# A change to a kernel

A Trainium2 kernel in Tile. Each change is traced through the code before it is run; then its result is given, and at the end why.

## The reference

~~~python
import numpy as np
import jax
import jax.numpy as jnp
def _softmax(x, axis=-1):
    return jax.nn.softmax(x, axis=axis)
def _gelu(x):
    return jax.nn.gelu(x, approximate=True)
def _silu(x):
    return jax.nn.silu(x)
def _sigmoid(x):
    return jax.nn.sigmoid(x)
def _layernorm(x, axis=-1, eps=1e-05):
    m = jnp.mean(x, axis=axis, keepdims=True)
    v = jnp.var(x, axis=axis, keepdims=True)
    return (x - m) / jnp.sqrt(v + eps)
def _scatter_add(tgt, idx, src, axis=0):
    return tgt.at[idx].add(src)
def _segment_sum(src, seg, n):
    return jax.ops.segment_sum(src, seg, n)
kernel_name = 'mk_seq_preln_d1_jaxref_r4_56402a'
def setup_inputs(seed: int=0):
    np.random.seed(seed)
    _w = jnp.asarray
    def _L0_attn_setup():
        import jax, jax.numpy as jnp
        import numpy as np
        EMBED_DIM = 512
        NUM_HEADS = 32
        HEAD_DIM = EMBED_DIM // NUM_HEADS
        BATCH = 2
        SEQ_LEN = 512
        key = jax.random.key(seed)
        ks = jax.random.split(key, 5)
        scale = 1.0 / np.sqrt(EMBED_DIM)
        x = jax.random.normal(ks[0], (BATCH, SEQ_LEN, EMBED_DIM), dtype=jnp.float32)
        Wq = jax.random.normal(ks[1], (EMBED_DIM, EMBED_DIM), dtype=jnp.float32) * scale
        Wk = jax.random.normal(ks[2], (EMBED_DIM, EMBED_DIM), dtype=jnp.float32) * scale
        Wv = jax.random.normal(ks[3], (EMBED_DIM, EMBED_DIM), dtype=jnp.float32) * scale
        Wo = jax.random.normal(ks[4], (EMBED_DIM, EMBED_DIM), dtype=jnp.float32) * scale
        return {'x': x, 'Wq': Wq, 'Wk': Wk, 'Wv': Wv, 'Wo': Wo}
    _L0_attn_in = _L0_attn_setup()
    def _L0_ffn_setup():
        import jax, jax.numpy as jnp
        import numpy as np
        HIDDEN = 512
        INTER = 1376
        LUT_SIZE = 16
        def _ghost_linear(x, idx, lut):
            w = lut[idx]
            return jnp.einsum('bsh,oh->bso', x, w)
        key = jax.random.key(seed)
        k_x, k_lut, k_g, k_u, k_d = jax.random.split(key, 5)
        x = jax.random.normal(k_x, (2, 1024, HIDDEN), dtype=jnp.float32)
        lut = jax.random.normal(k_lut, (LUT_SIZE,), dtype=jnp.float32) * 0.02
        gate_idx = jax.random.randint(k_g, (INTER, HIDDEN), 0, LUT_SIZE, dtype=jnp.int32)
        up_idx = jax.random.randint(k_u, (INTER, HIDDEN), 0, LUT_SIZE, dtype=jnp.int32)
        down_idx = jax.random.randint(k_d, (HIDDEN, INTER), 0, LUT_SIZE, dtype=jnp.int32)
        return {'x': x, 'lut': lut, 'gate_idx': gate_idx, 'up_idx': up_idx, 'down_idx': down_idx}
    _L0_ffn_in = _L0_ffn_setup()
    _d = {'L0_attn_x': _L0_attn_in['x'], 'L0_attn_Wq': _L0_attn_in['Wq'], 'L0_attn_Wk': _L0_attn_in['Wk'], 'L0_attn_Wv': _L0_attn_in['Wv'], 'L0_attn_Wo': _L0_attn_in['Wo'], 'L0_ffn_lut': _L0_ffn_in['lut'], 'L0_ffn_gate_idx': _L0_ffn_in['gate_idx'], 'L0_ffn_up_idx': _L0_ffn_in['up_idx'], 'L0_ffn_down_idx': _L0_ffn_in['down_idx']}
    _x0 = _d['L0_attn_x']
    _d['L0_attn_x'] = jax.random.normal(jax.random.fold_in(jax.random.key(seed), 1), (2, 2048, 512), dtype=_x0.dtype)
    del _x0
    return _d
def reference(L0_attn_x, L0_attn_Wq, L0_attn_Wk, L0_attn_Wv, L0_attn_Wo, L0_ffn_lut, L0_ffn_gate_idx, L0_ffn_up_idx, L0_ffn_down_idx):
    def _L0_attn_ref(x, Wq, Wk, Wv, Wo):
        import jax, jax.numpy as jnp
        import numpy as np
        EMBED_DIM = 512
        NUM_HEADS = 32
        HEAD_DIM = EMBED_DIM // NUM_HEADS
        BATCH = 2
        SEQ_LEN = 512
        q = jnp.einsum('bse,ef->bsf', x, Wq)
        k = jnp.einsum('bse,ef->bsf', x, Wk)
        v = jnp.einsum('bse,ef->bsf', x, Wv)
        qT = jnp.swapaxes(q, 1, 2)
        kT = jnp.swapaxes(k, 1, 2)
        vT = jnp.swapaxes(v, 1, 2)
        attn_scores = jnp.einsum('bes,bfs->bef', qT, kT) / np.sqrt(HEAD_DIM)
        attn_weights = jax.nn.softmax(attn_scores, axis=-1)
        attn_output = jnp.einsum('bef,bfs->bes', attn_weights, vT)
        attn_output = jnp.swapaxes(attn_output, 1, 2)
        return jnp.einsum('bse,ef->bsf', attn_output, Wo)
    def _L0_ffn_ref(x, lut, gate_idx, up_idx, down_idx):
        import jax, jax.numpy as jnp
        import numpy as np
        HIDDEN = 512
        INTER = 1376
        LUT_SIZE = 16
        def _ghost_linear(x, idx, lut):
            w = lut[idx]
            return jnp.einsum('bsh,oh->bso', x, w)
        gate = _ghost_linear(x, gate_idx, lut)
        up = _ghost_linear(x, up_idx, lut)
        h = jax.nn.silu(gate) * up
        return _ghost_linear(h, down_idx, lut)
    x = L0_attn_x
    x = x + _L0_attn_ref(_layernorm(x, axis=-1), L0_attn_Wq, L0_attn_Wk, L0_attn_Wv, L0_attn_Wo)
    x = x + _L0_ffn_ref(_layernorm(x, axis=-1), L0_ffn_lut, L0_ffn_gate_idx, L0_ffn_up_idx, L0_ffn_down_idx)
    return x
_drawn_inputs = setup_inputs
def setup_inputs(seed=0):
    import zlib
    import numpy as np
    out = dict(_drawn_inputs(seed))
    spreads = {}
    factors = {}
    for name, (base, spread) in spreads.items():
        noise = np.random.default_rng([zlib.crc32(name.encode()), seed]).standard_normal(out[name].shape)
        drawn = base * np.exp(spread * noise) if base else spread * noise
        out[name] = jnp.asarray(drawn.astype(out[name].dtype))
    for name, factor in factors.items():
        out[name] = (out[name] * factor).astype(out[name].dtype)
    return out
~~~

## The kernel

This version passes the check below. Parts that the changes do not touch are left out, as marked.

~~~python
# ... lines 1 to 4 stand in the diff
from concourse import mybir
from concourse._compat import with_exitstack
from concourse.masks import make_identity
F32 = mybir.dt.float32
BF16 = mybir.dt.bfloat16
I32 = mybir.dt.int32
I16 = mybir.dt.int16
AF = mybir.ActivationFunctionType
ALU = mybir.AluOpType
AX = mybir.AxisListType
ENG = mybir.EngineType
PSUM = bass.MemoryType.PSUM
DRAM = bass.MemoryType.DRAM
P = 128
H = 256
EPS = 1e-5
QK_SCALE = 0.25
@with_exitstack
def tile_attn_ffn(
    ctx: ExitStack,
    tc: tile.TileContext,
    x: bass.AP,
    wq: bass.AP,
    wk: bass.AP,
    wvT: bass.AP,
    wo: bass.AP,
# ... lines 31 to 35 left out
):
    nc = tc.nc
    B, S, E = x.shape
    KB = E // P
    NLUT = lut.shape[1]
    INTER = down_idx.shape[0]
    J = 4
    CH = J * P
    NCH = B * S // CH
    CPB = S // CH
    NBLK = NCH * J
    NPR = NCH // 2
    FT = [(f, min(P, INTER - f)) for f in range(0, INTER, P)]
    NFT = len(FT)
    NPAIR = NFT // 2
    assert E == 512 and NLUT == 16 and S % CH == 0 and NFT == 2 * NPAIR + 1
    assert B == 2 and NCH == 8
    Q = 32
    xr = x.rearrange("b s e -> (b s) e").rearrange("(c p j) e -> c p j e", p=P, j=J)
    outr = out.rearrange("b s e -> (b s) e").rearrange("(c p j) e -> c p j e", p=P, j=J)
    ctx.enter_context(
        tc.manual_schedule(engines={ENG.PE, ENG.Activation, ENG.DVE, ENG.SP})
    )
    const = ctx.enter_context(tc.tile_pool(name="const", bufs=1))
    small = ctx.enter_context(tc.tile_pool(name="small", bufs=3))
    wdp = ctx.enter_context(tc.tile_pool(name="wdp", bufs=1))
    dram = ctx.enter_context(tc.tile_pool(name="dram", bufs=1, space=DRAM))
    ident = const.tile([P, P], F32, tag="ident", name="ident")
    lut_sb = const.tile([P, NLUT], F32, tag="lut", name="lut_sb")
    lut_x = const.tile([P, NLUT // 2], I32, tag="lutx", name="lut_x")
    eps_sb = const.tile([P, 1], F32, tag="eps", name="eps_sb")
    lut_i = lut_sb.bitcast(I32)
    wd = wdp.tile([P, NFT, E], F32, tag="wd", name="wd")
    x1d = dram.tile([NCH, P, J, E], F32, tag="x1d", name="x1d")
    nd = dram.tile([NCH, J, P, E], F32, tag="nd", name="nd")
    hd = dram.tile([NCH, NFT, P, CH], F32, tag="hd", name="hd")
    keep = tc.alloc_tile_pool(name="keep", bufs=1)
# ... lines 73 to 79 stand in the diff
        nc.vector.tensor_tensor(dest, a, b, ALU.subtract)
    def add(dest, a, b):
        nc.vector.tensor_tensor(dest, a, b, ALU.add)
    class Norm:
        def __init__(self, c, name):
            self.name = f"{name}{c}"
            self.rstd = const.tile([P, J], F32, tag=f"rstd_{self.name}", name=f"rstd_{self.name}")
            self.nmr = const.tile([P, J], F32, tag=f"nmr_{self.name}", name=f"nmr_{self.name}")
            self.minus, self.scale = -1.0, 1.0
        def stats(self, j, block):
            if j == 0:
                self.mv = small.tile([P, J, 2], F32, tag="mv", name=f"mv_{self.name}")
                self.r0 = small.tile([P, J], F32, tag="r0", name=f"r0_{self.name}")
                self.q = small.tile([P, J], F32, tag="q", name=f"q_{self.name}")
            st = small.tile([P, 6], F32, tag="st", name=f"st_{self.name}_{j}")
            nc.vector.bn_stats(st, block)
            nc.vector.bn_aggr(self.mv[:, j, :], st)
        def sums(self, j, total, block):
            if j == 0:
                self.mv = small.tile([P, J, 2], F32, tag="mv", name=f"mv_{self.name}")
                self.r0 = small.tile([P, J], F32, tag="r0", name=f"r0_{self.name}")
                self.q = small.tile([P, J], F32, tag="q", name=f"q_{self.name}")
            mean, var = self.mv[:, j, 0:1], self.mv[:, j, 1:2]
            junk = xnp.tile([P, E], BF16, tag="junk", name=f"junk_{self.name}_{j}", bufs=1)
            nc.scalar.mul(mean, total, -1.0 / E)
            nc.scalar.activation(junk, block, AF.Square, bias=mean, accum_out=var)
            self.minus, self.scale = 1.0, 1.0 / E
        def sqrt(self, a, b):
            nc.scalar.activation(self.r0[:, a:b], self.mv[:, a:b, 1], AF.Sqrt, bias=eps_sb, scale=self.scale)
        def rest(self, a, b):
# ... lines 110 to 113 left out
            nc.vector.reciprocal(r0, r0)
            if self.scale != 1.0:
                nc.vector.tensor_scalar_mul(var, var, self.scale)
            stt(q, var, EPS, r0, ALU.add, ALU.mult)
            stt(q, q, -0.5, r0, ALU.mult, ALU.mult)
            stt(rstd, q, 1.5, r0, ALU.add, ALU.mult)
            stt(nmr, mean, self.minus, rstd, ALU.mult, ALU.mult)
        def normed(self, j, block):
            xn = xnp.tile([P, E], F32, tag="xn", name=f"xn_{self.name}_{j}", bufs=4)
            nc.scalar.activation(
                xn, block, AF.Identity, bias=self.nmr[:, j : j + 1],
                scale=self.rstd[:, j : j + 1],
            )
            return xn
    class Job:
        def __init__(self, name, rows, cols, load, dest, after, gate):
            self.name, self.rows, self.cols = name, rows, cols
            self.load, self.dest, self.after, self.gate = load, dest, after, gate
        def fetch(self, queue=nc.gpsimd):
            self.idx = gub.tile([P, 1024], I32, tag="idx", name=f"idx_{self.name}", bufs=2)[
                : self.rows, : self.cols
            ]
            self.load(queue, self.idx)
        def cast(self):
            self.b3 = self.bits("b3", 2)
            nc.scalar.copy(self.b3, self.idx)
        def bits(self, tag, bufs):
            t = gub.tile([P, 1024], I16, tag=tag, name=f"{tag}_{self.name}", bufs=bufs)
            return t[: self.rows, : self.cols]
        def ops(self):
            rows, f, idx, b3 = self.rows, self.cols / 1024, self.idx, self.b3
            vec = nc.vector
            w = self.dest()
# ... lines 147 to 149 left out
            yield 0.2 + 0.54 * f
            vec.tensor_scalar(idx, idx, 31, 31, ALU.logical_shift_left, ALU.arith_shift_right)
            yield 0.1 + 0.55 * f
            vec.tensor_scalar(b3, b3, 8, None, ALU.bitwise_and)
            yield 0.1 + 0.27 * f
            masks = [None, b1, b2, b3]
            def pick(level, at, dest):
                if level == 1:
                    k = at // 2
                    vec.tensor_scalar(
                        dest.bitcast(I32), idx, lut_x[:rows, k : k + 1],
                        lut_i[:rows, at : at + 1], ALU.bitwise_and, ALU.bitwise_xor,
                    )
                    yield 0.2 + 0.55 * f
                    return
                yield from pick(level - 1, at, dest)
                half = 1 << (level - 1)
                t = gub.tile(
                    [P, 1024], F32, tag="pick", name=f"{self.name}_{level}_{at}", bufs=3
                )[:rows, : self.cols]
                yield from pick(level - 1, at + half, t)
                vec.copy_predicated(dest, masks[level - 1], t)
                yield 0.1 + 1.17 * f
            yield from pick(4, 0, w)
            yield from self.after()
    gu = {}
    passed = [0]
    def gu_job(f):
        f0, rows = FT[f]
        n = KB * rows
        def load(queue, idx):
            queue.dma_start(idx[:, :n], gate_idx[:, KB * f0 : KB * f0 + n])
            queue.dma_start(idx[:, n:], up_idx[:, KB * f0 : KB * f0 + n])
        def dest():
            gu[f] = {
                "w": wgu.tile([P, 2, KB, P], F32, tag="w", name=f"w_{f}"),
                "s": wgu.tile([P, 3, 2, P], F32, tag="s", name=f"s_{f}"),
            }
            flat = gu[f]["w"].rearrange("p g k r -> p (g k r)")[:, : 2 * n]
            gu[f]["flat"] = flat
            return flat
        def after():
            flat = gu[f]["flat"].rearrange("p (g k r) -> p g k r", g=2, k=KB)
            a11, a12 = flat[:, 0, 0:2, :], flat[:, 0, 2:4, :]
            a21, a22 = flat[:, 1, 0:2, :], flat[:, 1, 2:4, :]
            s1, s2, s4 = (gu[f]["s"][:, q, :, :rows] for q in range(3))
            for op, d, u, v in (
                (add, s1, a21, a22), (sub, s2, s1, a11), (sub, a21, a11, a21), (sub, s4, a12, s2)
            ):
                op(d, u, v)
                yield 0.42
            gu[f].update(
                {"11": a11, "12": a12, "S3": a21, "22": a22, "S1": s1, "S2": s2, "S4": s4}
            )
        return Job(f"gu{f}", P, 2 * n, load, dest, after, lambda: f < 2 + passed[0])
    def down_job(i):
        f0, rows = FT[2 * i]
        n = 2 if i < NPAIR else 1
        def load(queue, idx):
            queue.dma_start(
                idx.rearrange("p (o e) -> p o e", o=n),
                down_idx[f0 : f0 + n * rows, :].rearrange("(o p) e -> p o e", o=n),
            )
# ... lines 213 to 221 stand in the diff
                yield None
            if i == 0:
                job.cast()
            for k, cost in enumerate(job.ops()):
                yield cost
                if k == 9 and i + 1 < len(jobs):
                    jobs[i + 1].cast()
            if i + 2 < len(jobs):
                jobs[i + 2].fetch()
    lookup = looked_up()
    owed = [0.0]
    def pump(us):
        owed[0] = min(owed[0] + us, 2 * us + 1.0)
        while owed[0] > 0:
            cost = next(lookup, None)
            if cost is None:
                return
            owed[0] -= cost
    xc = [room(f"x{c}", f"x_{c}") for c in range(NCH)]
    for j in range(J):
        nc.sync.dma_start(xc[0][:, j, :], xr[0][:, j, :])
    nc.sync.dma_start(xc[1], xr[1])
    nc.sync.dma_start(lut_sb, lut.to_broadcast([P, NLUT]))
    for c in range(2, 4):
        nc.sync.dma_start(xc[c], xr[c])
    jobs[0].fetch(nc.sync)
    for c in range(4, NCH):
        nc.sync.dma_start(xc[c], xr[c])
    jobs[1].fetch(nc.sync)
    def load_weight(src, tag, name):
        t = room(tag, name)
        nc.sync.dma_start(t, src.rearrange("(k p) f -> p k f", p=P))
        return t
    nc.gpsimd.memset(eps_sb, EPS)
    make_identity(nc, ident)
    nc.scalar.activation(small.tile([P, 1], F32, tag="warm", name="warm"), eps_sb, AF.Sqrt)
    pps = tc.alloc_tile_pool(name="pps", bufs=1, space=PSUM)
    def bank(name):
        return pps.tile([P, E], F32, tag="ps", name=name, bufs=8)
    ln1 = [Norm(c, "a") for c in range(NCH)]
    ln2 = [Norm(c, "f") for c in range(NCH)]
    gp = {}
    STORED = 4
    def gram(c, j):
        b = c // CPB
        if c % CPB == 0 and j == 0:
            gp[b] = [bank(f"gp_{b}_{i}") for i in range(KB)]
        xn = ln1[c].normed(j, xc[c][:, j, :])
        if c >= STORED:
            nc.sync.dma_start(nd[c, j], xn)
        for i in range(KB):
            nc.tensor.matmul(
# ... lines 274 to 279 stand in the diff
        for i in range(KB):
            nc.scalar.copy(gs[b][:, i, i * P :], gp[b][i][:, i * P :])
    def gram_mirror(b):
        g = gs[b]
        for m in range(1, KB):
            ps = bank(f"gt_{b}_{m}")
            for i in range(m):
                nc.tensor.transpose(
                    ps[:, i * P : (i + 1) * P], g[:, i, m * P : (m + 1) * P], ident
                )
            nc.scalar.copy(g[:, m, : m * P], ps[:, : m * P])
    def stats1(c, *js):
        for j in js:
            ln1[c].stats(j, xc[c][:, j, :])
    stats1(0, 0)
    ln1[0].sqrt(0, 1)
    ln1[0].rest(0, 1)
    stats1(0, 1)
    gram(0, 0)
    ln1[0].sqrt(1, 2)
    stats1(0, 2)
    ln1[0].rest(1, 2)
    gram(0, 1)
    stats1(0, 3)
    ln1[0].sqrt(2, 4)
    ln1[0].rest(2, 4)
    gram(0, 2)
    gram(0, 3)
    for a in range(0, J, 2):
        stats1(1, a, a + 1)
# ... lines 310 to 315 stand in the diff
            if c + 1 < NCH and j < 2:
                for i in (2 * j, 2 * j + 1):
                    ln1[c + 1].stats(i, xc[c + 1][:, i, :])
                if j == 1:
                    ln1[c + 1].sqrt(0, J)
            elif c + 1 < NCH and j == 2:
# ... lines 322 to 327 stand in the diff
                nc.vector.tensor_tensor(
                    lut_x, lut_pairs[:, :, 0], lut_pairs[:, :, 1], ALU.bitwise_xor
                )
            if c == CPB and j == 1:
                gram_out(0)
# ... lines 333 to 419 stand in the diff
        m = m_sb[k // (J * CPB)]
        for i in range(KB):
            nc.tensor.matmul(
                ys[k], nTs[k][:, i, :], m[:, i, :], start=(i == 0), stop=(i == KB - 1)
            )
    def added(k):
        c, j = divmod(k, J)
        total = small.tile([P, 1], F32, tag="total", name=f"total_{k}")
        nc.vector.scalar_tensor_tensor(
            block(k), ys[k], 1.0, block(k), ALU.mult, ALU.add, accum_out=total
        )
        ln2[c].sums(j, total, block(k))
        if j == J - 1:
            ln2[c].sqrt(0, J)
            nc.sync.dma_start(x1d[c], xc[c])
    def f_normed(k):
        xfs[k] = ln2[k // J].normed(k % J, block(k))
    def f_turned(k, bank):
        c, j = k // J, k % J
        if j == 0:
            xb[c] = room(f"x{c - 1}" if c else "a0", f"xb_{c}")
        ps = bank(f"xt_{k}")
        for i in range(KB):
            nc.tensor.transpose(
                ps[:, i * P : (i + 1) * P], xfs[k][:, i * P : (i + 1) * P], ident
            )
        nc.scalar.copy(
            xb[c][:, :, j * P : (j + 1) * P], ps.rearrange("p (k t) -> p k t", k=KB)
        )
    def f_summed(p):
        r = {}
        def half(tag, h):
            if tag not in r:
                r[tag] = halves.get(tag)
                if r[tag] is None:
                    r[tag] = halves[tag] = room(tag, f"xT_{tag}")
            return r[tag][:, 2 * h : 2 * h + 2, :]
        t1, t2, t4 = (half(*at) for at in SUMS_AT[p])
        b11, b21 = xb[2 * p][:, 0:2, :], xb[2 * p][:, 2:4, :]
        b12, b22 = xb[2 * p + 1][:, 0:2, :], xb[2 * p + 1][:, 2:4, :]
        sub(t1, b12, b11)
        sub(t2, b22, t1)
        sub(b12, b22, b12)
        sub(t4, b21, t2)
        xs[p] = {"11": b11, "21": b21, "22": b22, "T3": b12, "T1": t1, "T2": t2, "T4": t4}
    halves = {}
    SUMS_AT = [
        [("a1", 0), ("a1", 1), ("a2", 0)],
        [("a2", 1), ("a3", 0), ("a3", 1)],
        [("sq0", 0), ("sq0", 1), ("sq1", 0)],
        [("sq1", 1), (f"x{NCH - 1}", 0), (f"x{NCH - 1}", 1)],
    ]
    def side(k, bank):
        if 0 <= k - 7 < NBLK:
            f_turned(k - 7, bank)
        if k - 1 < NBLK:
            added(k - 1)
        if k % J == 1 and 0 <= (k - 5) // J < NCH:
            ln2[(k - 5) // J].rest(0, J)
        if 0 <= k - 6 < NBLK:
            f_normed(k - 6)
# ... lines 481 to 503 stand in the diff
        return fps.tile([P, E], F32, tag=tag, name=name, bufs=2)
    def mm(ps, pairs, first):
        for i, (lhsT, rhs) in enumerate(pairs):
            nc.tensor.matmul(
                ps, lhsT, rhs, start=first and i == 0, stop=i == len(pairs) - 1,
                skip_group_check=not first,
            )
    class GateUp:
        def __init__(self, f, p):
            self.f, self.p, self.rows = f, p, FT[f][1]
            self.name = f"{f}_{p}"
        def pairs(self, a, b):
            return [(gu[self.f][a][:, kk, :], xs[self.p][b][:, kk, :]) for kk in range(2)]
        def view(self, tag):
            return psum(tag, f"{tag}_g_{self.name}")[: self.rows, :]
        def temp(self, tag, bufs=1):
            t = ffn.tile([P, CH], F32, tag=tag, name=f"{tag}_{self.name}", bufs=bufs)
            return t[: self.rows, :]
        def store(self, h, c):
            nc.sync.dma_start(hd[c, self.f, : self.rows, :], h)
        def a1(self):
            self.a = self.view("a")
            mm(self.a, self.pairs("11", "11"), True)
            self.p1 = self.temp("p1")
            nc.scalar.copy(self.p1, self.a)
        def c1(self):
            self.c = self.view("c")
            mm(self.c, self.pairs("S3", "T3"), True)
            self.p7 = self.temp("p7")
            nc.scalar.copy(self.p7, self.c)
        def a2(self):
            mm(self.a, self.pairs("S2", "T2"), False)
            self.u2 = self.temp("u2")
            nc.scalar.copy(self.u2, self.a)
        def c2(self):
            mm(self.c, self.pairs("22", "T4"), False)
            self.c21 = self.temp("c21")
            add(self.c21, self.c, self.u2)
        def b(self):
            b = self.view("b")
            mm(b, self.pairs("12", "21"), True)
            self.h0 = self.temp("h0", 2)
            add(self.h0, b, self.p1)
            nc.scalar.activation(self.h0, self.h0, AF.Silu)
        def a3(self):
            mm(self.a, self.pairs("S1", "T1"), False)
            self.c22 = self.temp("c22")
            add(self.c22, self.a, self.p7)
            nc.vector.tensor_tensor(self.h0, self.h0, self.c21, ALU.mult)
            self.store(self.h0, 2 * self.p)
        def a4(self):
            mm(self.a, self.pairs("S4", "22"), False)
            self.h1 = self.temp("h1", 2)
            nc.scalar.activation(self.h1, self.a, AF.Silu)
        def end(self):
            nc.vector.tensor_tensor(self.h1, self.h1, self.c22, ALU.mult)
            self.store(self.h1, 2 * self.p + 1)
    class Line:
        def __init__(self, between):
            self.last, self.between = None, between
        def run(self, u):
            u.a1()
            self.between()
            u.c1()
            self.between()
            last, self.last = self.last, u
            if last is not None:
                last.a4()
                self.between()
            u.a2()
            self.between()
            u.c2()
            if last is not None:
                last.end()
            self.between()
            u.b()
            self.between()
            u.a3()
            self.between()
        def flush(self):
            self.last.a4()
            self.last.end()
            self.last = None
    todo = []
    def between():
# ... lines 589 to 595 stand in the diff
        side(k, tr)
        if k == NBLK + 1:
            f_summed(2)
    todo += [lambda k=k: drained(k) for k in range(NBLK, NBLK + 7)]
    todo.append(lambda: f_summed(3))
    wd_ops = []
    hps = {}
    def down_sums(pool):
        ops = []
        for i in range(NPAIR):
            t = pool.tile([P, 3, H], F32, tag=f"t{i}", name=f"dT_{i}")
            t1, t2, t4 = (t[:, q, :] for q in range(3))
            b11, b12 = wd[:, 2 * i, :H], wd[:, 2 * i, H:]
            b21, b22 = wd[:, 2 * i + 1, :H], wd[:, 2 * i + 1, H:]
            wd_ops.append(
                {"11": b11, "T3": b12, "21": b21, "22": b22, "T1": t1, "T2": t2, "T4": t4}
            )
            ops += [
                lambda v=(t1, b12, b11): sub(*v), lambda v=(t2, b22, t1): sub(*v),
                lambda v=(b12, b22, b12): sub(*v), lambda v=(t4, b21, t2): sub(*v),
            ]
        return ops
    class Hidden:
        ROOMS = [("a0", "x0", "a1"), ("a2", "a3", "x3")]
        def __init__(self, c):
            self.c = c
            self.tiles = []
            for i in range(NPAIR):
                h = hps[c % 2].tile([P, 2, CH], F32, tag=f"h{i}", name=f"h_{c}_{i}")
                nc.sync.dma_start(h, hd[c, 2 * i : 2 * i + 2].rearrange("o p t -> p o t"))
                self.tiles.append(h)
        def rest_of(self):
            c, rows = self.c, FT[NFT - 1][1]
            self.hr = hps[c % 2].tile([P, CH], F32, tag="hr", name=f"hr_{c}")[:rows]
            nc.sync.dma_start(self.hr, hd[c, NFT - 1, :rows, :])
        def sums(self):
            c, rows = self.c, FT[NFT - 1][1]
            places = []
            for tag in self.ROOMS[c % 2]:
                t = room(tag, f"hs_{c}_{tag}").rearrange("p j (q h) -> p (j q) h", h=H)
                places += [t[:, 0:3, :], t[:, 3:6, :]]
            self.pairs, ops = [], []
            for h, s in zip(self.tiles, places):
                a11, a21 = h[:, 0, :H], h[:, 0, H:]
                a12, a22 = h[:, 1, :H], h[:, 1, H:]
                s1, s2, s4 = (s[:, q, :] for q in range(3))
                self.pairs.append(
                    {"11": a11, "12": a12, "S3": a21, "22": a22, "S1": s1, "S2": s2, "S4": s4}
                )
                ops += [
                    lambda v=(s1, a21, a22): add(*v), lambda v=(s2, s1, a11): sub(*v),
                    lambda v=(a21, a11, a21): sub(*v), lambda v=(s4, a12, s2): sub(*v),
                ]
            h, s = self.hr, places[NPAIR][:rows, 0, :]
            self.rest = {"1": h[:, :H], "2": h[:, H:], "12": s}
            ops.append(lambda v=(s, h[:, :H], h[:, H:]): sub(*v))
            return ops
    class Down:
        def __init__(self, h, jj):
            self.h, self.c, self.jj, self.name = h, h.c, jj, f"{h.c}_{jj}"
            self.r = []
            if h.c % 2 == 0 and jj == 0:
                for q in range(2):
                    rows_in[q] = room(f"x{1 + q}", f"r_{h.c}_{q}")
            for i, j in enumerate((jj, 2 + jj)):
                t = rows_in[h.c % 2][:, 2 * jj + i, :]
                nc.sync.dma_start(t, x1d[h.c][:, j, :])
                self.r.append(t)
        def at(self, a):
            return a[:, self.jj * P : (self.jj + 1) * P]
        def pairs(self, a, b):
            return [(self.at(self.h.pairs[i][a]), wd_ops[i][b]) for i in range(NPAIR)]
        def rest(self, a, b):
            rows = FT[NFT - 1][1]
            w = wd[:rows, NFT - 1, :]
            return [(self.at(self.h.rest[a]), w[:, :H] if b == "1" else w[:, H:])]
        def view(self, tag):
            return psum(tag, f"{tag}_d_{self.name}")[:, :H]
        def temp(self, tag):
            return dtp.tile([P, H], F32, tag="dt", name=f"{tag}_d_{self.name}")
        def onto(self, r, e, v):
            q = self.r[r][:, e * H : (e + 1) * H]
            add(q, q, v)
        def a1(self):
            self.a = self.view("a")
            mm(self.a, self.pairs("11", "11"), True)
            p1 = self.temp("p1")
            nc.scalar.copy(p1, self.a)
            self.onto(0, 0, p1)
        def c1(self):
            self.cc = self.view("c")
            mm(self.cc, self.pairs("S3", "T3"), True)
            p7 = self.temp("p7")
            nc.scalar.copy(p7, self.cc)
            self.onto(1, 1, p7)
        def a2(self):
            mm(self.a, self.pairs("S2", "T2"), False)
            u2 = self.temp("u2")
            nc.scalar.copy(u2, self.a)
            self.onto(1, 0, u2)
        def c2(self):
            mm(self.cc, self.pairs("22", "T4") + self.rest("2", "1"), False)
            self.onto(1, 0, self.cc)
        def b(self):
            b = self.view("b")
            mm(b, self.pairs("12", "21") + self.rest("1", "1"), True)
            self.onto(0, 0, b)
        def a3(self):
            mm(self.a, self.pairs("S1", "T1") + self.rest("2", "2"), False)
# ... lines 705 to 710 left out
        def end(self):
            pass
# ... lines 713 to 718 left out
    for f in range(NFT):
        while "S4" not in gu[f]:
            next(lookup)
        if f == NFT - 1:
# ... lines 723 to 725 left out
            for name in ("hp0", "dT"):
                hps[name] = tc.alloc_tile_pool(
                    name=name, bufs=1, side="right", reuse_waits="tile"
# ... lines 729 to 744 left out
    for c in range(NCH):
        nxt = None
        for jj in range(2):
            if c == 0 and jj == 0:
# ... lines 749 to 751 left out
                hps[1] = tc.alloc_tile_pool(name="hp1", bufs=1, reuse_waits="tile")
                dtp = tc.alloc_tile_pool(name="dt", bufs=6, reuse_waits="tile")
# ... lines 754 to 778 left out
    return np.ascontiguousarray(np.concatenate(blocks, axis=1))
# ... lines 780 to 810 left out
~~~

## The check

Each version is built for the chip and then run in the instruction-level simulator with its race detector on. The run must end, and the outputs must be finite and agree with the reference within bounds. A version can fail by a data race, a semaphore race, a deadlock, NaN or inf, wrong values, a read of memory that it has not written, or a refusal by the build. The simulator fills memory that was never written with NaN and refuses most reads of bytes that still belong to an earlier tile. Tile gives a tile its slot at its first write; tiles of one tag take their slots in the order in which the code first writes them, while other ready work may be reordered; a deadlock over slots is found when the kernel is built. The race detector takes semaphore waits and drains, with what follows from them, as order. Queue order serves between TensorE's matmuls and transposes, except in the row-tile case below; on another engine it does not order a compute instruction's write after an earlier compute instruction's read, whatever the distance. It also counts as data races, when nothing orders them, two engines on one PSUM bank and 32-partition quadrant, reads included; two matmuls from different row tiles of one tiling mode into one bank and quadrant; and two Pool instructions in which different Q7 cores both read or both write the same 16 partitions, the cores being counted from each operand's start partition. A wait on an engine's compute instruction covers its earlier compute instructions. Most reads of SBUF or PSUM bytes last written under another tensor's name are refused, padding included.

## Change 1, to the kernel above

~~~diff
--- before.py
+++ after.py
@@ -1,4 +1,3 @@
-import itertools
 from contextlib import ExitStack
 import concourse.bass as bass
 import concourse.tile as tile
@@ -73,7 +72,7 @@
     def room(tag, name):
         return keep.tile([P, J, E], F32, tag=tag, name=name)
     wgu = tc.alloc_tile_pool(name="wgu", bufs=2)
-    nlp = tc.alloc_tile_pool(name="nlp", bufs=1)
+    sums = tc.alloc_tile_pool(name="sums", bufs=10)
     gub = tc.alloc_tile_pool(name="gub", bufs=1, side="right")
     xnp = tc.alloc_tile_pool(name="xnp", bufs=1, side="right")
     def sub(dest, a, b):
@@ -213,9 +212,9 @@
         def dest():
             return wd[:rows, 2 * i : 2 * i + n, :].rearrange("p o e -> p (o e)")
         return Job(f"wd{i}", rows, n * E, load, dest, lambda: iter(()), lambda: True)
-    jobs = [gu_job(0), gu_job(1)]
-    jobs += [down_job(i) for i in range(NPAIR + 1)]
-    jobs += [gu_job(f) for f in range(2, NFT)]
+    jobs = [gu_job(0), gu_job(1)] + [down_job(i) for i in range(NPAIR - 1)]
+    jobs += [gu_job(2), gu_job(3), down_job(NPAIR - 1), gu_job(4), gu_job(5), down_job(NPAIR)]
+    jobs += [gu_job(f) for f in range(6, NFT)]
     def looked_up():
         for i, job in enumerate(jobs):
             while not job.gate():
@@ -274,6 +273,38 @@
                 gp[b][i][:, i * P :], xn[:, i * P : (i + 1) * P], xn[:, i * P :],
                 start=c % CPB == 0 and j == 0, stop=c % CPB == CPB - 1 and j == J - 1,
             )
+    class Operand(dict):
+        def __init__(self, name, todo):
+            self.name, self.todo = name, [lambda op=op: op() for op in todo]
+        def new(self, tag):
+            self[tag] = sums.tile([P, 2, H], F32, tag="e", name=f"{tag}_{self.name}")
+            return self[tag]
+    def left(t, name, order=("S2", "S4", "S1")):
+        a11, a21 = t[:, 0:2, :H], t[:, 0:2, H:]
+        a12, a22 = t[:, 2:4, :H], t[:, 2:4, H:]
+        def s3():
+            for tag in order:
+                o.new(tag)
+            sub(a21, a11, a21)
+            o.update({"11": a11, "12": a12, "22": a22, "S3": a21})
+        o = Operand(name, [
+            s3, lambda: sub(o["S2"], a22, a21), lambda: sub(o["S4"], a12, o["S2"]),
+            lambda: add(o["S1"], o["S2"], a11),
+        ])
+        return o
+    def right(t, name, order=("T2", "T4", "T1")):
+        b11, b12 = t[:, 0:2, :H], t[:, 0:2, H:]
+        b21, b22 = t[:, 2:4, :H], t[:, 2:4, H:]
+        def t3():
+            for tag in order:
+                o.new(tag)
+            sub(b12, b22, b12)
+            o.update({"11": b11, "21": b21, "22": b22, "T3": b12})
+        o = Operand(name, [
+            t3, lambda: add(o["T2"], b12, b11), lambda: sub(o["T4"], b21, o["T2"]),
+            lambda: sub(o["T1"], b22, o["T2"]),
+        ])
+        return o
     gs = {}
     def gram_out(b):
         gs[b] = room(f"sq{b}", f"g_{b}")
@@ -310,6 +341,7 @@
         ln1[1].sqrt(a, a + 2)
         ln1[1].rest(a, a + 2)
     lut_pairs = lut_i.rearrange("p (k two) -> p k two", two=2)
+    ahead = []
     for c in range(1, NCH):
         for j in range(J):
             gram(c, j)
@@ -322,6 +354,10 @@
                 pump(0.6)
                 ln1[c + 1].rest(0, J)
                 pump(0.6)
+            elif ahead:
+                for op in ahead[:4]:
+                    op()
+                del ahead[:4]
             else:
                 pump(1.9)
             if c == 1 and j == 2:
@@ -333,87 +369,146 @@
             if c == CPB + 1 and j == 3:
                 wk_sb = load_weight(wk, "a0", "wk_sb")
                 wq_sb = load_weight(wq, "a1", "wq_sb")
+                wk_ops = right(wk_sb, "wk")
+                ahead += wk_ops.todo
             if c == CPB and j == 3:
                 gram_mirror(0)
-    def product(lhsT, rhs, name, by_slots=False):
-        for m in range(KB):
-            ps = bank(f"{name}_ps_{m}")
-            for k in range(KB):
-                cols = lhsT[:, k, m * P : (m + 1) * P]
-                if by_slots:
-                    cols = lhsT[:, k, :].rearrange("p (c m) -> p m c", m=KB)[:, m, :]
-                nc.tensor.matmul(
-                    ps, cols, rhs[:, k, :],
-                    start=(k == 0), stop=(k == KB - 1),
+                g_ops = [left(gs[0], "g_0")]
+                ahead += g_ops[0].todo
+    class Square:
+        def __init__(self, a, b, dest, name):
+            self.a, self.b, self.name = a, b, name
+            self.c11, self.c12 = dest[:, 0:2, :H], dest[:, 0:2, H:]
+            self.c21, self.c22 = dest[:, 2:4, :H], dest[:, 2:4, H:]
+        def mm(self, ps, a, b, first):
+            for m in range(2):
+                for k in range(2):
+                    nc.tensor.matmul(
+                        ps[:, m, :], self.a[a][:, k, m * P : (m + 1) * P], self.b[b][:, k, :],
+                        start=first and m == k == 0, stop=k == 1,
+                        skip_group_check=not (first and m == 0),
+                    )
+        def view(self, tag):
+            return bank(f"{tag}_{self.name}").rearrange("p (m h) -> p m h", m=2)
+        def stages(self):
+            u = self.view("ea")
+            self.mm(u, "11", "11", True)
+            nc.scalar.copy(self.c11, u)
+            yield
+            v = self.view("ec")
+            self.mm(v, "S3", "T3", True)
+            nc.scalar.copy(self.c22, v)
+            yield
+            self.mm(u, "S2", "T2", False)
+            nc.scalar.copy(self.c21, u)
+            yield
+            self.mm(v, "22", "T4", False)
+            add(self.c21, v, self.c21)
+            yield
+            self.mm(u, "S1", "T1", False)
+            add(self.c22, u, self.c22)
+            yield
+            w = self.view("eb")
+            self.mm(w, "12", "21", True)
+            add(self.c11, w, self.c11)
+            yield
+            self.mm(u, "S4", "22", False)
+            nc.scalar.copy(self.c12, u)
+            yield
+    def square(a, b, dest, name, beside):
+        for i, _ in enumerate(Square(a, b, dest, name).stages()):
+            for op in beside.get(i, ()):
+                op()
+            pump(0.6)
+    to_store = iter([divmod(k, J) for k in range(STORED * J)])
+    def n_stored():
+        c, j = next(to_store)
+        nc.sync.dma_start(nd[c, j], ln1[c].normed(j, xc[c][:, j, :]))
+    class Softmax:
+        def __init__(self, a, name):
+            self.a, self.name = a, name
+            def cols(tag):
+                return small.tile([P, KB], F32, tag=tag, name=f"{tag}_{name}")
+            self.mx, self.nb, self.sum, self.inv = (cols(t) for t in ("mx", "nb", "sum", "inv"))
+        def exp(self, h):
+            r = slice(2 * h, 2 * h + 2)
+            nc.vector.reduce_max(self.mx[:, r], self.a[:, r, :], axis=AX.X)
+            nc.vector.tensor_scalar_mul(self.nb[:, r], self.mx[:, r], -QK_SCALE)
+            for m in range(2 * h, 2 * h + 2):
+                nc.scalar.activation(
+                    self.a[:, m, :], self.a[:, m, :], AF.Exp, bias=self.nb[:, m : m + 1],
+                    scale=QK_SCALE, accum_out=self.sum[:, m : m + 1],
                 )
-            yield m, ps
-    def product_to(dest, lhsT, rhs, name, at=lambda m: None, by_slots=False):
-        for m, ps in product(lhsT, rhs, name, by_slots):
-            nc.scalar.copy(dest[:, m, :], ps)
-            pump(3.1)
-            at(m)
-        return dest
+        def end(self, h):
+            r = slice(2 * h, 2 * h + 2)
+            nc.vector.reciprocal(self.inv[:, r], self.sum[:, r])
+            for m in range(2 * h, 2 * h + 2):
+                nc.scalar.activation(
+                    self.a[:, m, :], self.a[:, m, :], AF.Copy, scale=self.inv[:, m : m + 1]
+                )
     gram_out(1)
-    to_store = iter([divmod(k, J) for k in range(STORED * J)])
-    def n_stored(n=1):
-        for c, j in itertools.islice(to_store, n):
-            nc.sync.dma_start(nd[c, j], ln1[c].normed(j, xc[c][:, j, :]))
-    p1 = [
-        product_to(
-            room("a2", "p1_0"), gs[0], wk_sb, "p1_0",
-            lambda m: gram_mirror(1) if m == 1 else n_stored(),
-        ),
-        product_to(room("a3", "p1_1"), gs[1], wk_sb, "p1_1", lambda m: n_stored(1 + m % 2)),
-    ]
+    g = [g_ops[0], left(gs[1], "g_1")]
+    wq_ops = left(wq_sb, "wq", ("S2", "S1", "S4"))
+    p1 = [room(f"a{2 + b}", f"p1_{b}") for b in range(B)]
+    p1_ops = [right(p1[b], f"p1_{b}") for b in range(B)]
+    assert not ahead
+    square(g[0], wk_ops, p1[0], "p1_0", {
+        1: [lambda: gram_mirror(1)], 3: [n_stored], 4: g[1].todo[:2], 5: g[1].todo[2:],
+        6: [n_stored],
+    })
+    square(g[1], wk_ops, p1[1], "p1_1", {
+        0: [n_stored], 1: [n_stored], 2: wq_ops.todo[:2], 3: wq_ops.todo[2:],
+        4: [*p1_ops[0].todo[:2], n_stored], 5: p1_ops[0].todo[2:], 6: [n_stored],
+    })
     wo_sb = load_weight(wo, "a0", "wo_sb")
-    att, last = [], None
-    def softmax_end(a, m, sums, name):
-        inv = small.tile([P, 1], F32, tag="inv", name=f"inv_{name}")
-        nc.vector.reciprocal(inv, sums)
-        nc.scalar.activation(a[:, m, :], a[:, m, :], AF.Copy, scale=inv)
-    for b in range(B):
-        a = room(f"sq{b}", f"a_{b}")
-        for m, ps in product(wq_sb, p1[b], f"s_{b}"):
-            pump(2.2)
-            mx = small.tile([P, 1], F32, tag="mx", name=f"mx_{b}_{m}")
-            nc.vector.reduce_max(mx, ps, axis=AX.X)
-            nb = small.tile([P, 1], F32, tag="nb", name=f"nb_{b}_{m}")
-            nc.vector.tensor_scalar_mul(nb, mx, -QK_SCALE)
-            if last is not None:
-                softmax_end(*last)
-            sums = small.tile([P, 1], F32, tag="sums", name=f"sums_{b}_{m}")
-            nc.scalar.activation(
-                a[:, m, :], ps, AF.Exp, bias=nb, scale=QK_SCALE, accum_out=sums
+    wo_ops = right(wo_sb, "wo")
+    att = [room(f"sq{b}", f"a_{b}") for b in range(B)]
+    soft = [Softmax(att[b], f"{b}") for b in range(B)]
+    att_ops = [left(att[b], f"att_{b}", ("S1", "S2", "S4")) for b in range(B)]
+    square(wq_ops, p1_ops[0], att[0], "s_0", {
+        0: [n_stored], 1: [n_stored], 2: [*p1_ops[1].todo[:2], n_stored],
+        3: [*p1_ops[1].todo[2:], n_stored], 4: [lambda: soft[0].exp(1)],
+        5: [lambda: soft[0].end(1)], 6: [n_stored],
+    })
+    square(wq_ops, p1_ops[1], att[1], "s_1", {
+        0: [lambda: soft[0].exp(0)], 1: [lambda: soft[0].end(0)], 2: [n_stored],
+        3: [*wo_ops.todo[:2], n_stored], 4: [*wo_ops.todo[2:], lambda: soft[1].exp(1)],
+        5: [*att_ops[0].todo[:2], lambda: soft[1].end(1)], 6: att_ops[0].todo[2:],
+    })
+    wvT_sb = room("a1", "wvT_sb")
+    for k in range(KB):
+        for i in range(KB):
+            nc.sync.dma_start(
+                wvT_sb[:, k, :].rearrange("p (m c) -> p m c", m=KB)[:, :, i * Q : (i + 1) * Q],
+                wvT[k * P : (k + 1) * P, i * P : (i + 1) * P].rearrange("p (m a) -> p m a", a=Q),
             )
-            last = a, m, sums, f"{b}_{m}"
-            n_stored()
-        att.append(a)
-    pump(0.8)
-    softmax_end(*last)
-    wvT_sb = load_weight(wvT, "a1", "wvT_sb")
-    t1 = [
-        product_to(room(f"a{2 + b}", f"t1_{b}"), att[b], wo_sb, f"t1_{b}") for b in range(B)
-    ]
-    m_sb, nls, nTs, ys, xfs = [], {}, {}, {}, {}
+    wv_ops = left(wvT_sb, "wv", ("S2", "S1", "S4"))
+    t1 = [room(f"a{2 + b}", f"t1_{b}") for b in range(B)]
+    t1_ops = [right(t1[b], f"t1_{b}", ("T1", "T2", "T4")) for b in range(B)]
+    square(att_ops[0], wo_ops, t1[0], "t1_0", {
+        0: [lambda: soft[1].exp(0)], 1: [lambda: soft[1].end(0)], 2: att_ops[1].todo[:2],
+        3: att_ops[1].todo[2:], 4: [n_stored], 5: [n_stored],
+    })
+    square(att_ops[1], wo_ops, t1[1], "t1_1", {
+        3: wv_ops.todo[:2], 4: [*wv_ops.todo[2:], t1_ops[0].todo[0]], 5: t1_ops[0].todo[1:],
+    })
+    nls, nTs, ys, xfs = {}, {}, {}, {}
     xb, xs = {}, {}
     def block(k):
         return xc[k // J][:, k % J, :]
-    def n_load(h):
-        if h < NBLK // 2:
-            c, j = divmod(2 * h, J)
-            nls[h] = nlp.tile([P, 2 * (P // Q), P], F32, tag="nl", name=f"nl_{h}", bufs=2)
-            rows = nd[c, j : j + 2].rearrange("j (t b) e -> b (j t) e", b=Q)
+    def n_load(k):
+        if k < NBLK:
+            c, j = divmod(k, J)
+            nls[k] = sums.tile([P, P // Q, P], F32, tag="e", name=f"nl_{k}")
+            rows = nd[c, j].rearrange("(t b) e -> b t e", b=Q)
             for i in range(KB):
-                nc.sync.dma_start(nls[h][i * Q : (i + 1) * Q], rows[:, :, i * P : (i + 1) * P])
+                nc.sync.dma_start(nls[k][i * Q : (i + 1) * Q], rows[:, :, i * P : (i + 1) * P])
     def n_turned(k):
         if k < NBLK:
-            n = P // Q
-            nTs[k] = nlp.tile([P, KB, P], F32, tag="nT", name=f"nT_{k}", bufs=4)
+            nTs[k] = sums.tile([P, KB, P], F32, tag="e", name=f"nT_{k}")
             nc.vector.transpose(
                 nTs[k].rearrange("p m (t b) -> p m t b", b=Q),
-                nls[k // 2][:, n * (k % 2) : n * (k % 2) + n, :].rearrange(
-                    "p t (a m) -> p m t a", a=Q
-                ),
+                nls[k].rearrange("p t (m a) -> p m t a", a=Q),
             )
     def y_product(k):
         ys[k] = bank(f"y_{k}")
@@ -481,23 +576,21 @@
         done = (k - 12) // J
         if k % J == 0 and done in (1, 3):
             f_summed(done // 2)
-    n_load(0)
-    n_load(1)
-    m_sb.append(product_to(room("sq0", "m_0"), wvT_sb, t1[0], "m_0", by_slots=True))
-    m_sb.append(product_to(room("sq1", "m_1"), wvT_sb, t1[1], "m_1", by_slots=True))
-    n_turned(0)
-    n_turned(1)
-    n_load(2)
+    m_sb = [room(f"sq{b}", f"m_{b}") for b in range(B)]
+    square(wv_ops, t1_ops[0], m_sb[0], "m_0", {2: t1_ops[1].todo[:2], 3: t1_ops[1].todo[2:]})
+    square(wv_ops, t1_ops[1], m_sb[1], "m_1", {
+        0: [lambda: n_load(0)], 3: [lambda: n_turned(0), lambda: n_load(1)],
+        6: [lambda: n_turned(1), lambda: n_load(2), lambda: n_load(3)],
+    })
     for k in range(NBLK):
         n_turned(k + 2)
-        if k % 2:
-            n_load((k + 1) // 2 + 2)
+        n_load(k + 4)
         y_product(k)
         if k >= 1:
             side(k, bank)
-        pump(0.3)
+        pump(1.0)
     pps.release()
-    nlp.release()
+    sums.release()
     ffn = tc.alloc_tile_pool(name="ffn", bufs=1, reuse_waits="tile")
     fps = tc.alloc_tile_pool(name="fps", bufs=1, space=PSUM, reuse_waits="tile")
     def psum(tag, name):
@@ -589,7 +682,7 @@
         if todo:
             todo.pop(0)()
         else:
-            pump(0.8)
+            pump(0.9)
     def tr(name):
         return psum("tr", name)
     def drained(k):
~~~

### Trace

1. The diff in order.
- `itertools` goes. Pool `nlp` (16384 B) becomes `sums`, tag `e`, 10 slots of 2048 B.
- `jobs` is reordered.
- `Operand`, `left` and `right` are new; `left` and `right` write one block each in place and take three `e` tiles each.
- `ahead` runs such sums in the gram loop.
- `product` becomes `Square`, in banks `ea`, `ec` and `eb`. Softmax now works in SBUF on `sq0`/`sq1`.
- `n_stored` loses its count argument. `wvT_sb` is loaded with permuted columns.
- `n_load` and `n_turned` work on one block in tag `e`. Pump costs change.

2. Is the job order complete? `down_job` 0..3, gu2, gu3, down 4, gu4, gu5, down 5, then gu6..10. With NPAIR 5 this is down 0..5 and gu 0..10, each once. Each gu gate, `f < 2 + passed[0]`, still meets its f in rising order. Closed, except that the lines raising `passed` are not printed.

3. Algebra of the operands. `left`: S3 = a11-a21, S2 = a22-S3, S4 = a12-S2, S1 = S2+a11 = a21+a22. `right`: T3 = b22-b12, T2 = T3+b11, T4 = b21-T2, T1 = b22-T2 = b12-b11. Stages: u = P1, goes to c11; v = S3T3, goes to c22; u += S2T2, goes to c21; v += a22T4 and c21 = v+c21; u += S1T1 and c22 = u+c22; c11 = a12b21+c11; u += S4b22, goes to c12. These are the Winograd sums, so the values hold.

4. Does the second half of a bank overwrite correctly? A view is [128, 2, 256] fp32, 2048 B, one bank. Only m=k=0 has `start`. The Trainium skill's PSUM page says that such a matmul clears the bits of the whole bank on the quadrants written, and that a matmul without it overwrites where the bit is clear. So m=1, k=0 overwrites, k=1 adds, and later stages add in both halves. The adds take one PSUM and one SBUF input, legal on the Vector engine. Bank reads between matmuls are ordered by Tile's dependencies.

5. `ahead`. At c=4, j=3 the four g_0 ops are queued after `gram_mirror(0)`. c=5, j=3 runs them, then loads wk and queues four more; c=6, j=3 runs those. `assert not ahead` holds. For g_1, the mirror is at stage 1 and the sums at stages 4 and 5, so `s3` does not spoil the mirror's source.

6. Can ten `e` slots deadlock? Counting tiles with a later use: g_0 and wk, 6. In p1_0, stage 5: S4 of g_0, wk's 3 and g_1's 3, 7. In s_0, stage 3: wq's 3, T1 of p1_0 and p1_1's 3, 7. In m_1, stage 0: wv's 3, t1_1's 3 and nl_0, 7. In the main loop: nl for k+3 and k+4, nT for k..k+2, 5. The count stays under 10 throughout.

7. Space, in bytes: wd 22528, keep 14 x 8192 = 114688, wgu 14336, sums 20480, xnp 9216; gub 28672 if the unseen b1 and b2 have one buffer each; const about 1664, small 960. The total is 212544 against about 212992. The buffer counts of b1 and b2 are left out; two each would already have put the old `ffn` stage (18432 in that place) at 214592, over the limit. It fits on that basis, narrowly.

8. Softmax timing. Rows 2..3 of att_0 are finished at stages 3 and 4, and `exp(1)` is at stage 4. Rows 0..1 are finished at stages 5 and 6, and `exp(0)` is in the next square. `end(1)` and `end(0)` both precede att_0's `s3` at s_1, stage 5. For att_1, `exp(0)` and `end(0)` run in t1_0, stages 0 and 1, before its sums at stage 2. `reduce_max` of [128,2,512] gives [128,2]. Fine.

9. Does the wvT permutation match `n_turned`? `wvT_sb` column m*128+i*32+a holds feature i*128+m*32+a. `nls` partition i*32+b, element m*32+a, goes to nT partition i*32+a, slot m, again feature i*128+m*32+a. The layouts agree. The DMA shapes are [128,4,32] on both sides, and for `n_load` [32,4,128] on both.

10. Who writes every block of `nd` before `n_load` reads it? `gram` stores only `if c >= STORED`, so c = 4..7. Blocks k = 0..15 depend on `n_stored`, where each call now advances `next(to_store)` once. All seven stages run once per square. Calls:
- p1_0: stages 3, 6: 2, total 2.
- p1_1: stages 0, 1, 4, 6: 4, total 6.
- s_0: stages 0, 1, 2, 3, 6: 5, total 11.
- s_1: stages 2, 3: 2, total 13.
- t1_0: stages 4, 5: 2, total 15.
- t1_1, m_0, m_1: none.
So k = 0..14 are written, the last being nd[3, 2]. Block 15, nd[3, 3], has no call.

11. Is this also short in the old code? There, p1_0 gave 3 (m = 0, 2, 3), p1_1 gave 1+2+1+2 = 6 and the score loop 8: 17 calls, with `islice` tolerating the excess over 16. All 16 were stored. Could a later call fill in? The main loop has only `n_turned`, `n_load`, `y_product`, `side` and `pump`; the changed region is printed in full, and the omitted lines after it come once all blocks are consumed.

12. The consequence. At k = 11 the loop runs `n_load(15)`, whose source is `nd[3, 3]`: four DMAs of [32, 4, 128] from DRAM bytes of tile `nd` never written. `n_turned(15)` and `y_product(15)` would then carry the NaN fill into `added(15)` and the output rows of block 15.

13. Weighing. The algebra, slot count, permutation and bank bits close. Space is tight but appears to fit. The missing sixteenth store is certain on every schedule, and its first effect is a read of never-written DRAM at `n_load(15)`; NaN in the output would be its continuation. The forecast is a failure by reading unwritten memory.

Verdict before the run: it reads memory that it has not written, or goes out of bounds (chance of passing: 4 in 100).

### Result

The version produced NaN or inf.

~~~text
NonfiniteError: nd_74 has 16384 nan elements, 100%
~~~

## Trying a fix

Steps 10 and 12 found it. `nd_74` is DRAM tile `nd`; 16384 is 32 x 4 x 128, one of the four reads in `n_load(15)`, and 100% means that none of `nd[3, 3]` was written. The sixteenth `n_stored`, missing after `t1_0`'s stage 5, must come before that load.

~~~diff
--- before.py
+++ after.py
@@ -488,5 +488,5 @@
     square(att_ops[0], wo_ops, t1[0], "t1_0", {
         0: [lambda: soft[1].exp(0)], 1: [lambda: soft[1].end(0)], 2: att_ops[1].todo[:2],
-        3: att_ops[1].todo[2:], 4: [n_stored], 5: [n_stored],
+        3: att_ops[1].todo[2:], 4: [n_stored], 5: [n_stored], 6: [n_stored],
     })
     square(att_ops[1], wo_ops, t1[1], "t1_1", {
~~~

The calls now number 2 + 4 + 5 + 2 + 3 = 16, so `nd[3, 3]` is stored before the main loop and `xc[3]` is still unchanged there. The patch takes one more turn of `xn`, which has four buffers, and no new space. The build and the slot order already held in the failing run. What remains is a fault in the later phases that the NaN read hid, such as the reordered lookups or the accuracy of the Winograd sums. Chance of passing: 88 in 100.

The patched version passed the check.

The run confirms that the missing store was the fault and that no second one lay behind it under this check; the patched version was not run on a chip. The patch cures the fault: it writes the sixteenth block from `xc[3]`, adds no order beyond that of the store itself, and gives up nothing of the change. A free stage 0, 1 or 2 of `t1_1` would serve as well.

## Why change 1 failed

The deciding rule is the check's NaN fill of never-written memory, together with the count of blocks in the code. A chip would be harmed as well. The last 128-row block of chunk 3 would be computed from whatever DRAM held, and no store supplies the right values.

The older code was protected by a surplus. It asked for 3 + 6 + 8 = 17 blocks in 3 + 4 + 8 = 15 calls, since p1_1 called `n_stored(1 + m % 2)`, and `itertools.islice` absorbed the one in excess.

The trace in hindsight. Step 10 decided it, by counting the calls square by square, and step 12's k = 11 also recounts. Step 11 is false where it says "17 calls": the older code made 15 calls, two of which asked for two blocks each. Its conclusion that all 16 blocks were stored holds.

Step 7 rested on left-out lines for the buffers of `b1` and `b2`, and step 2 on those that raise `passed`. The patched version differs from the failing one in a single store call, so its pass settles that the space fits, that ten `e` slots suffice, and that the job order, the operand sums and the column permutation of `wvT_sb` stand under this check.

To carry over. When a change spreads a fixed number of stores over hand-written schedule tables and drops a count argument and a helper that tolerated a surplus, count the blocks stored against the blocks that are later loaded. At one block per call, sixteen blocks need sixteen calls before the last load.
